# A change to a kernel

A Trainium2 kernel in Tile for eight cores. Each change is traced through the code before it is run; then its result is given, and at the end why.

## The inputs

The reference program's inputs, by name, type and shape, before any split over the cores:

~~~text
x: bfloat16 [4, 32, 32, 16]
L0_conv_M: bfloat16 [32, 32, 1, 32, 32, 1]
L0_conv_Wp: bfloat16 [32, 32, 1, 32, 32, 1]
L0_conv_G: bfloat16 [32, 32, 3, 3, 16, 16]
L1_conv_M: bfloat16 [32, 32, 1, 32, 32, 1]
L1_conv_Wp: bfloat16 [32, 32, 1, 32, 32, 1]
L1_conv_G: bfloat16 [32, 32, 3, 3, 16, 16]
L2_conv_M: bfloat16 [32, 32, 1, 32, 32, 1]
L2_conv_Wp: bfloat16 [32, 32, 1, 32, 32, 1]
L2_conv_G: bfloat16 [32, 32, 3, 3, 16, 16]
L3_conv_h0: bfloat16 [16, 16, 1, 1]
L3_conv_numerators: bfloat16 [4, 16, 16, 8, 8]
L3_conv_denumerator: bfloat16 [16, 16, 8, 8]
~~~

## The kernel

This version passes the check below.

~~~python
import numpy as np
import ml_dtypes
import concourse.bass as bass
import concourse.tile as tile
from concourse import mybir
BF = mybir.dt.bfloat16
F32 = mybir.dt.float32
ALU = mybir.AluOpType
AF = mybir.ActivationFunctionType
AX = mybir.AxisListType
ET = mybir.EngineType
EPS = 1e-5
CORES = ("core_a", "core_b", "hbm")
N_STAGES = 12
OFFS = (0, 1, 2, 3)
def input_shard_spec():
    spec = {}
    for l in range(3):
        spec[f"L{l}_conv_M"] = (CORES, None, None, None, None, None)
        spec[f"L{l}_conv_Wp"] = (CORES, None, None, None, None, None)
        spec[f"L{l}_conv_G"] = (CORES, None, None, None, None, None)
    spec["L3_conv_h0"] = (None, CORES, None, None)
    spec["L3_conv_numerators"] = (None, None, CORES, None, None)
    spec["L3_conv_denumerator"] = (None, CORES, None, None)
    return spec
def _tables():
    bf = ml_dtypes.bfloat16
    p = np.arange(128)
    t = {}
    t["ident"] = np.eye(128, dtype=np.float32).astype(bf)
    slot = np.where(p % 32 < 24, p % 32, 0)
    t["dmask"] = (slot[:, None] == np.arange(24)[None, :]).astype(np.float32)
    t["jf"] = np.concatenate(
        [p[:, None] // 16 == np.arange(8)[None, :], -1.0 * (p[:, None] % 16 == np.arange(16)[None, :])],
        axis=1).astype(np.float32)
    tt, c = (p // 16) % 2, p % 16
    gm = np.zeros((128, 2, 8), np.float32)
    gm[p, tt, c // 2] = 1.0
    t["gmask"] = gm.reshape(128, 16)
    same = (c[:, None] // 2 == c[None, :] // 2)
    t["gsum"] = (same / 2048.0).astype(np.float32)
    neg = np.zeros((4, 16, 32, 16), np.float32)
    for k in range(16):
        neg[:, k, :, k] = -1.0
    t["negi"] = neg.reshape(4, 16, 512).astype(bf)
    t["neg1"] = np.broadcast_to(-np.eye(16, dtype=np.float32).reshape(1, 256), (128, 256)).astype(bf)
    k1, k2 = np.meshgrid(np.arange(32), np.arange(17), indexing="ij")
    k1, k2 = k1.ravel().astype(np.float64), k2.ravel().astype(np.float64)
    tw = np.zeros((65, 2, 640), np.float64)
    w0 = 2 * np.pi / 32
    for s in range(8):
        for u in range(8):
            ph = w0 * (k1 * (s + 1) + k2 * (u + 1))
            tw[s * 8 + u, 0, :544] = np.cos(ph)
            tw[s * 8 + u, 1, :544] = -np.sin(ph)
    for s, u in [(0, j) for j in range(9)] + [(j, 0) for j in range(1, 9)]:
        ph = w0 * (k1 * s + k2 * u)
        tw[64, 0, :544] += np.cos(ph)
        tw[64, 1, :544] += -np.sin(ph)
    tw[64, 0, 544:] = 1.0
    tw = tw.reshape(65, 1280)
    hi = tw.astype(bf)
    t["tw"] = np.stack([hi, (tw - hi.astype(np.float64)).astype(bf)], axis=1).reshape(65, 2560)
    wk = np.where((k2 == 0) | (k2 == 16), 1.0, 2.0) / 1024.0
    s, u = np.meshgrid(np.arange(32), np.arange(32), indexing="ij")
    s, u = s.ravel(), u.ravel()
    ph = w0 * (k1[:, None] * s[None, :] + k2[:, None] * u[None, :])
    ic = np.zeros((2, 640, 1024), np.float64)
    ic[0, :544] = wk[:, None] * np.cos(ph)
    ic[1, :544] = -wk[:, None] * np.sin(ph)
    t["ic"] = ic.reshape(2, 5, 128, 1024).transpose(2, 1, 0, 3).reshape(128, 10240).astype(np.float32).astype(bf)
    u4, v = p // 32, p % 32
    sel = np.zeros((128, 8, 4, 4), np.float32)
    sel[p, v % 8, u4, v // 8] = 1.0
    t["sel"] = sel.reshape(128, 128).astype(bf)
    ri = np.zeros((8, 128, 4, 4, 32), np.float32)
    v8, i = p // 16, p % 16
    for r in range(8):
        for vb in range(4):
            for q in range(128):
                if i[q] // 2 == r:
                    ri[r, q, vb, i[q] % 2, vb * 8 + v8[q]] = 1.0
    t["ri"] = ri.reshape(8, 128, 512).astype(bf)
    return t
def kernel(tc, ins, outs):
    nc = tc.nc
    out = outs[0]
    tabs = {k: nc.inline_tensor(v, name=f"tab_{k}") for k, v in _tables().items()}
    hp = nc.dram_tensor("h_pad", [16, 2, 32, 64], BF)
    from contextlib import ExitStack
    with ExitStack() as es:
        ctx = es.enter_context
        cst = ctx(tc.sbuf_pool(name="cst", bufs=1))
        wk = ctx(tc.sbuf_pool(name="wk", bufs=2))
        dpool = ctx(tc.sbuf_pool(name="dpool", bufs=3))
        img = ctx(tc.sbuf_pool(name="img", bufs=2))
        psc = ctx(tc.psum_pool(name="psc", bufs=8))
        clk = {"pe": 0.0, "a": 0.0, "d": 0.0}
        freed = []
        def bank(shape, dt):
            if len(freed) >= 8:
                clk["pe"] = max(clk["pe"], freed[-8])
            freed.append(clk["pe"] + 700)
            return psc.tile(shape, dt, name="cv")
        def const(name, shape, dt, src, eng):
            tl = cst.tile(shape, dt, name=name)
            eng.dma_start(out=tl[:], in_=src)
            return tl
        X = [[cst.tile([128, 8, 16], BF, name=f"x_{l}_{b}") for b in range(4)] for l in range(3)]
        XO = [[cst.tile([128, 16], BF, name=f"xo_{l}_{b}") for b in range(4)] for l in range(3)]
        XT = [None] + [[cst.tile([128, 8, 128], BF, name=f"xt_{l}_{b}") for b in range(4)] for l in (1, 2)]
        XW = [[None] * 4 for l in range(3)]
        RX = [cst.tile([128, 8, 16], BF, name=f"rx_{b}") for b in range(4)]
        YL = cst.tile([64, 8, 32], BF, name="yl")
        x = ins["x"]
        def load_x(b, eng):
            eng.dma_start(out=X[0][b][:], in_=x[b].rearrange("(k u) v c -> (u v) k c", u=4))
        G = [cst.tile([128, 5, 512], BF, name=f"g_{l}") for l in range(3)]
        taps = {0: (0, 1), 1: (3, 4), 2: (6, 7), 3: (2, 5), 4: (8, None)}
        def load_g(l, engs):
            src = ins[f"L{l}_conv_G"].rearrange("r j h w c f -> r (h w c) j f")
            n = 0
            def go(out, in_):
                nonlocal n
                engs[n % len(engs)].dma_start(out=out, in_=in_)
                n += 1
            for r in range(4):
                lo = 32 * r
                dst = G[l][lo:lo + 32].rearrange("p k (j f) -> p k j f", f=16)
                for k in range(3):
                    go(dst[:, k], src[r, 48 * k:48 * k + 32])
                go(dst[0:16, 3], src[r, 32:48])
                go(dst[16:32, 3], src[r, 80:96])
                go(dst[0:16, 4], src[r, 128:144])
                go(G[l][lo + 16:lo + 32, 4, :], tabs["negi"][r])
        ones = cst.tile([128, 128], BF, name="ones")
        nc.vector.memset(ones[:], 1.0 / 2048)
        eps = cst.tile([128, 1], F32, name="eps")
        nc.vector.memset(eps[:], EPS)
        warm = cst.tile([128, 1], F32, name="warm")
        load_x(0, nc.sync)
        ident = const("ident", [128, 128], BF, tabs["ident"][:, :], nc.scalar)
        gnat = cst.tile([128, 10, 16, 16], BF, name="gnat")
        nc.sync.dma_start(
            out=gnat[:, 0:9].rearrange("p t c f -> p (t c f)"), in_=ins["L0_conv_G"].rearrange("r j h w c f -> (r j) (h w c f)"))
        nc.scalar.activation(warm[:], eps[:], AF.Sqrt)
        gmask = const("gmask", [128, 2, 8], F32, tabs["gmask"][:, :].rearrange("p (a g) -> p a g", a=2), nc.sync)
        nc.sync.dma_start(out=gnat[:, 9].rearrange("p c f -> p (c f)"), in_=tabs["neg1"][:, :])
        load_x(1, nc.sync)
        WN, MN, WT, MT, RS = {}, {}, {}, {}, {}
        WB = {}
        def load_wb(l, eng):
            WB[l] = wk.tile([128, 4, 1024], BF, name="wb")
            src = ins[f"L{l}_conv_Wp"].rearrange("i j a p q b -> i j (a p q b)")
            for r in range(4):
                eng.dma_start(out=WB[l][:, r, :], in_=src[r, 24:32].unsqueeze(1).to_broadcast([8, 16, 1024]))
        load_wb(0, nc.sync)
        def load_wm(l, eng):
            MN[l] = wk.tile([128, 1024], BF, name="mnat")
            WN[l] = wk.tile([128, 1024], BF, name="wnat")
            eng.dma_start(out=MN[l][:], in_=ins[f"L{l}_conv_M"].rearrange("i j a p q b -> (i j) (a p q b)"))
            eng.dma_start(out=WN[l][:], in_=ins[f"L{l}_conv_Wp"].rearrange("i j a p q b -> (i j) (a p q b)"))
        load_x(2, nc.sync)
        load_wm(0, nc.sync)
        load_x(3, nc.sync)
        pid = nc.sync.partition_id()
        for b in range(4):
            nc.sync.dma_start(
                out=XO[0][b][:], in_=x[b, bass.ds(pid * 4, 4)].rearrange("u v c -> (u v) c"))
        dmask = const("dmask", [128, 24], F32, tabs["dmask"][:, :], nc.sync)
        jf = const("jf", [128, 24], F32, tabs["jf"][:, :], nc.sync)
        WZ = [cst.tile([128, 8, 4, 32], BF, name=f"wz_{i}") for i in range(2)]
        FZ = [cst.tile([128, 4, 32], F32, name=f"fz_{i}") for i in range(2)]
        for z in WZ + FZ:
            nc.gpsimd.memset(z[:], 0.0)
        one1 = cst.tile([128, 1], BF, name="one1")
        nc.gpsimd.memset(one1[:], 1.0)
        Q = []
        for i in range(2):
            pair = []
            for h in range(2):
                q = cst.tile([128, 34, 34], BF, name=f"q_{i}_{h}")
                (nc.gpsimd if i else nc.vector).memset(q[:], 0.0)
                pair.append(q)
            Q.append(pair)
        SP = {}
        AD, IMG, R, D, ACC, ST, XD, F = {}, {}, {}, {}, {}, {}, {}, {}
        def use(eng, ns):
            k = "a" if eng is nc.scalar else "d" if eng is nc.vector else None
            if k:
                clk[k] = max(clk[k], clk["pe"]) + ns
        XZ = []
        def zeros_late():
            for b in range(4):
                if not b:
                    HS["hs"] = cst.tile([128, 8, 64], BF, name="hs")
                    nc.gpsimd.memset(HS["hs"][:], 0.0)
                z = cst.tile([128, 240], BF, name=f"xz_{b}")
                nc.gpsimd.memset(z[:], 0.0)
                XZ.append(z)
        def gturn(k):
            dst = G[0][:, k].bitcast(F32).rearrange("p (j f) -> p f j", f=8)
            t0, t1 = taps[k][0], taps[k][1] if taps[k][1] is not None else 9
            src = gnat[:].rearrange("p t c f -> p (t c f)").bitcast(F32).rearrange(
                "p (t c f) -> p f t c", c=16, f=8)[:, :, t0:t1 + 1:t1 - t0, :]
            nc.vector.transpose(dst, src)
        def warm_pe(n):
            junk = bank([128, 512], F32)
            for _ in range(n):
                nc.tensor.matmul(junk[:, 0:128], ones[:], ones[:], start=True, stop=True)
        def turn(l, which):
            nat = (MN if which == "m" else WN)[l]
            ps = bank([128, 8, 128], BF)
            for k in range(8):
                nc.tensor.transpose(ps[:, k, :], nat[:, 128 * k:128 * k + 128], ident[:])
            if which == "m":
                tl = wk.tile([128, 8, 128], BF, name="mt")
                MT[l] = tl
                nc.scalar.copy(tl[:], ps[:])
                use(nc.scalar, 1000)
            else:
                WT[l] = WZ[l % 2]
                nc.vector.tensor_copy(
                    WT[l][:, :, :, 0:24], ps[:].rearrange("p k (r j) -> p k r j", r=4)[:, :, :, 0:24])
                use(nc.vector, 600)
        def rowsum(l):
            ps = bank([128, 1], F32)
            for k in range(8):
                nc.tensor.matmul(ps[:], MT[l][:, k, :], one1[:], start=(k == 0), stop=(k == 7))
            RS[l] = wk.tile([128, 1], F32, name="rs")
            nc.scalar.copy(RS[l][:], ps[:])
        def square(l, b, eng):
            x2 = wk.tile([128, 128], BF, name="x2")
            xf = X[l][b][:].rearrange("p k c -> p (k c)")
            eng.tensor_tensor(out=x2[:], in0=xf, in1=xf, op=ALU.mult)
            ST[l, b] = [x2]
            use(eng, 400)
        def moments(l, b):
            x2 = ST[l, b][0]
            xf = X[l][b][:].rearrange("p k c -> p (k c)")
            ps = bank([128, 2, 128], F32)
            clk["pe"] += 300
            nc.tensor.matmul(ps[:, 0, :], ones[:], xf, start=True, stop=True)
            nc.tensor.matmul(ps[:, 1, :], ones[:], x2[:], start=True, stop=True)
            me = wk.tile([128, 2, 8], F32, name="me")
            nc.vector.tensor_reduce(
                out=me[:], in_=ps[:].rearrange("p q (k g e) -> p q g k e", k=8, g=8), axis=AX.XY, op=ALU.add)
            ST[l, b].append(me)
            use(nc.vector, 330)
        def variance(l, b, eng):
            me = ST[l, b][1]
            va = wk.tile([128, 8], F32, name="va")
            eng.tensor_tensor(out=va[:], in0=me[:, 0], in1=me[:, 0], op=ALU.mult)
            eng.tensor_tensor(out=va[:], in0=me[:, 1], in1=va[:], op=ALU.subtract)
            eng.tensor_scalar(out=va[:], in0=va[:], scalar1=0.0, scalar2=None, op0=ALU.max)
            ST[l, b].append(va)
        def root(l, b):
            sq = wk.tile([128, 8], F32, name="sq")
            nc.scalar.activation(sq[:], ST[l, b][2][:], AF.Sqrt, bias=eps[:])
            ST[l, b].append(sq)
            use(nc.scalar, 200)
        def affine(l, b, eng):
            _, me, _, sq = ST[l, b]
            ad = cst.tile([128, 2, 8], F32, name=f"ad_{l}_{b}")
            nc.vector.reciprocal(ad[:, 0], sq[:])
            nc.vector.scalar_tensor_tensor(
                out=ad[:, 1], in0=me[:, 0], scalar=-1.0, in1=ad[:, 0], op0=ALU.mult, op1=ALU.mult)
            AD[l, b] = ad
            use(nc.vector, 200)
            pr = wk.tile([128, 2, 2, 8], F32, name="pr")
            eng.tensor_tensor(
                out=pr[:], in0=ad[:].unsqueeze(2).to_broadcast([128, 2, 2, 8]),
                in1=gmask[:].unsqueeze(1).to_broadcast([128, 2, 2, 8]), op=ALU.mult)
            ST[l, b].append(pr)
        def columns(l, b):
            pr = ST[l, b][4]
            sd = wk.tile([128, 4], F32, name="sd")
            src = pr[:].rearrange("p a h g -> p (a h) g")
            nc.vector.tensor_reduce(out=sd[:], in_=src, axis=AX.X, op=ALU.add)
            ST[l, b].append(sd)
            use(nc.vector, 100)
        def widen(l, b, eng):
            xd = wk.tile([128, 8, 8, 16], BF, name="xd", bufs=3)
            eng.tensor_copy(xd[:], X[l][b][:].unsqueeze(2).to_broadcast([128, 8, 8, 16]))
            XD[l, b] = xd
            use(eng, 335)
        def planes(l, b, rows=((0, 32),)):
            sd = ST[l, b][5]
            pss = []
            for i in range(1 if b else 2):
                xd = XD[l, b]
                ps = bank([128, 32, 32], BF)
                for k in range(8):
                    nc.tensor.transpose(
                        ps[:, 4 * k:4 * k + 4, :].rearrange("p u v -> p (u v)"),
                        xd[:, k].rearrange("p a c -> p (a c)"), ident[:])
                pss.append(ps)
            q0, q1 = Q[(l * 4 + b) % 2]
            clk["pe"] += 700
            IMG[l, b] = [None] * 3
            for lo, hi in rows:
                nc.vector.tensor_scalar(
                    out=q1[:, 1 + lo:1 + hi, 1:33], in0=pss[0][:, lo:hi], scalar1=sd[:, 1:2], scalar2=sd[:, 3:4],
                    op0=ALU.mult, op1=ALU.add)
                use(nc.vector, 720)
                nc.scalar.activation(
                    q0[:, 1 + lo:1 + hi, 1:33], pss[-1][:, lo:hi], AF.Identity, bias=sd[:, 2:3], scale=sd[:, 0:1])
                clk["a"] = max(clk["a"], clk["d"])
                use(nc.scalar, 1100)
                yield
        def plane_of(l, b, half):
            sd = ST[l, b][5]
            src = XT[l][b][:].rearrange("p r (u v) -> p (r u) v", v=32)
            q = Q[(l * 4 + b) % 2][half]
            if half:
                nc.scalar.activation(
                    q[:, 1:33, 1:33], src, AF.Identity, bias=sd[:, 3:4], scale=sd[:, 1:2])
                use(nc.scalar, 1100)
            else:
                IMG[l, b] = [None] * 3
                nc.gpsimd.tensor_scalar(
                    out=q[:, 1:33, 1:33], in0=src, scalar1=sd[:, 0:1], scalar2=sd[:, 2:3],
                    op0=ALU.mult, op1=ALU.add)
        def planes_all(l, b):
            list(planes(l, b))
        def taps_of(l, b, n, eng, lo=0, hi=34):
            q0, q1 = Q[(l * 4 + b) % 2]
            rows = 34 if n == 0 else 32
            hi = min(hi, rows)
            if lo == 0:
                IMG[l, b][n] = img.tile([128, rows, 32], BF, name=f"i{n}")
            t = IMG[l, b][n]
            in0 = (q0[:, :, 0:32], q0[:, 0:32, 2:34], q0[:, 2:34, 2:34])[n]
            in1 = (q1[:, :, 1:33], q1[:, 1:33, 2:34], q1[:, 1:33, 1:33])[n]
            eng.tensor_tensor(out=t[:, lo:hi], in0=in0[:, lo:hi], in1=in1[:, lo:hi], op=ALU.add)
            use(eng, 20 * (hi - lo))
        def first(l, bs):
            n = len(bs)
            ps = bank([128, n, 16], F32)
            clk["pe"] += 200 * n
            for i, b in enumerate(bs):
                for k in range(8):
                    nc.tensor.matmul(ps[:, i], MT[l][:, k, :], X[l][b][:, k, :], start=(k == 0), stop=(k == 7))
            f = wk.tile([128, n, 8, 2], F32, name=f"f{n}", bufs=2)
            nc.scalar.copy(f[:].rearrange("p n g e -> p n (g e)"), ps[:])
            use(nc.scalar, 100)
            for i, b in enumerate(bs):
                F[l, b] = f[:, i]
        def first_end(l, b):
            f, ad = F[l, b], AD[l, b]
            sh = [128, 8, 2]
            nc.gpsimd.tensor_tensor(out=f, in0=f, in1=ad[:, 0].unsqueeze(2).to_broadcast(sh), op=ALU.mult)
            t = wk.tile([128, 8], F32, name="ft")
            nc.gpsimd.tensor_scalar(out=t[:], in0=ad[:, 1], scalar1=RS[l][:], scalar2=None, op0=ALU.mult)
            nc.gpsimd.tensor_tensor(out=f, in0=f, in1=t[:].unsqueeze(2).to_broadcast(sh), op=ALU.add)
            r = cst.tile([128, 16], F32, name=f"r_{l}_{b}")
            nc.gpsimd.tensor_tensor(out=r[:], in0=f.rearrange("p g e -> p (g e)"), in1=XO[l][b][:], op=ALU.add)
            R[l, b] = r
        def wpart(l, b, ks):
            if 0 in ks:
                ACC[l, b] = bank([128, 24, 16], F32)
            acc = ACC[l, b][:].rearrange("p j f -> p (j f)")
            for k in ks:
                if k == 7:
                    for r in range(4):
                        nc.tensor.matmul(
                            acc[32 * r:32 * r + 32, 0:16], FZ[b % 2][:, r, :], jf[:, 8:24],
                            start=False, stop=False, tile_position=(0, 32 * r))
                for r in range(4):
                    nc.tensor.matmul(
                        acc[32 * r:32 * r + 32, :], WT[l][:, k, r, :],
                        D[l, b, k // 4][:, r, 384 * (k % 4):384 * (k % 4) + 384],
                        start=(k == 0), stop=(k == 7), tile_position=(0, 32 * r))
            clk["pe"] += 197 * len(ks) + 330
        def fuse(l, b, eng):
            sp = SP[l, b]
            ss = wk.tile([128, 4], F32, name="ss")
            eng.tensor_tensor(out=ss[:], in0=sp[:, :, 0], in1=sp[:, :, 1], op=ALU.add)
            eng.tensor_tensor(
                out=FZ[b % 2][:, :, 24:32], in0=ss[:].unsqueeze(2).to_broadcast([128, 4, 8]),
                in1=jf[:, 0:8].unsqueeze(1).to_broadcast([128, 4, 8]), op=ALU.mult)
        def wend(l, b, fast):
            acc = ACC[l, b]
            xn = XO[l + 1][b][:] if l < 2 else XZ[b][:, 112:128]
            pr = wk.tile([128, 24, 16], F32, name="prod")
            mask = dmask[:].unsqueeze(2).to_broadcast([128, 24, 16])
            if fast:
                nc.vector.tensor_tensor(out=pr[:], in0=acc[:], in1=mask, op=ALU.mult)
                sec = wk.tile([128, 16], F32, name="sec")
                nc.vector.tensor_reduce(out=sec[:], in_=pr[:].rearrange("p j f -> p f j"), axis=AX.X, op=ALU.add)
                nc.vector.tensor_tensor(out=xn, in0=R[l, b][:], in1=sec[:], op=ALU.subtract)
            else:
                nc.scalar.copy(pr[:], acc[:])
                use(nc.scalar, 400)
                tt = nc.gpsimd.tensor_tensor
                tt(out=pr[:], in0=pr[:], in1=mask, op=ALU.mult)
                for n in (12, 6, 3):
                    tt(out=pr[:, 0:n], in0=pr[:, 0:n], in1=pr[:, n:2 * n], op=ALU.add)
                for n in (1, 2):
                    tt(out=pr[:, 0], in0=pr[:, 0], in1=pr[:, n], op=ALU.add)
                tt(out=xn, in0=R[l, b][:], in1=pr[:, 0], op=ALU.subtract)
            freed[-1] = max(freed[-1], clk["a"])
            if l < 2:
                share(X[l + 1][b], xn, sems[4 * l + b])
                xw = wk.tile([128, 8, 16], BF, name="xw")
                nc.gpsimd.tensor_copy(xw[:], xn.unsqueeze(1).to_broadcast([128, 8, 16]))
                XW[l + 1][b] = xw
        def turn_own(l, b):
            ps = bank([128, 128], BF)
            nc.tensor.transpose(ps[:], XW[l][b][:].rearrange("p a c -> p (a c)"), ident[:])
            xt = wk.tile([128, 128], BF, name="xto")
            nc.scalar.copy(xt[:], ps[:])
            use(nc.scalar, 250)
            share(XT[l][b], xt[:], sems[14 + 4 * (l - 1) + b])
        def share(dst, src, sem, pat="R p f -> S p R f"):
            inc = cc.remote_dma_broadcast_einops(dst[:], src, remote_sem=sem, repeat=pat)
            cc.wait_inc(sem, inc, acquire=[dst[:]])
        HS = {}
        def filt_load():
            HS["tw"] = const("tw", [65, 2, 2, 640], BF, tabs["tw"][:, :].rearrange("p (h a f) -> p h a f", h=2, a=2), nc.sync)
            HS["ic"] = const(
                "big", [128, 5, 2, 1024], BF, tabs["ic"][:, :].rearrange("p (q a f) -> p q a f", q=5, a=2), nc.sync)
            HS["sel"] = const("sel", [128, 8, 16], BF, tabs["sel"][:, :].rearrange("p (a f) -> p a f", a=8), nc.sync)
            HS["gsum"] = const("gsum", [128, 128], F32, tabs["gsum"][:, :], nc.sync)
            HS["ri"] = const(
                "ri", [128, 4, 128], BF, tabs["ri"][bass.ds(pid, 1)].rearrange("o p (a f) -> p (o a) f", a=4), nc.sync)
            nat = cst.tile([64, 64], BF, name="tapnat")
            nc.sync.dma_start(out=nat[0:32], in_=ins["L3_conv_denumerator"].rearrange("i j s t -> (i j) (s t)"))
            nc.sync.dma_start(out=nat[32:64], in_=ins["L3_conv_numerators"][0].rearrange("i j s t -> (i j) (s t)"))
            h0 = cst.tile([32, 1], BF, name="h0")
            nc.sync.dma_start(out=h0[:], in_=ins["L3_conv_h0"].rearrange("i j a b -> (i j) (a b)"))
            HS["nat"], HS["h0"] = nat, h0
        def filt_spec():
            tp = cst.tile([65, 64], BF, name="taps")
            nc.gpsimd.memset(tp[64:65, 0:32], 1.0)
            nc.gpsimd.memset(tp[64:65, 32:64], 0.0)
            ps = bank([64, 64], BF)
            nc.tensor.transpose(ps[:], HS["nat"][:], ident[0:64, 0:64])
            nc.scalar.copy(tp[0:64, :], ps[:])
            HS["tp"] = tp
        def filt_freq():
            tp = HS["tp"]
            sp = cst.tile([128, 5, 2, 64], F32, name="spec")
            for lo, hi in ((0, 4), (4, 5)):
                ps = bank([128, hi - lo, 2, 64], F32)
                for q in range(lo, hi):
                    for a in range(2):
                        for h in range(2):
                            nc.tensor.matmul(ps[:, q - lo, a, :], HS["tw"][:, h, a, 128 * q:128 * q + 128], tp[:],
                                             start=(h == 0), stop=(h == 1))
                nc.scalar.copy(sp[:, lo:hi], ps[:])
            ar, br = sp[:, :, 0, 0:32], sp[:, :, 0, 32:64]
            ai, bi = sp[:, :, 1, 0:32], sp[:, :, 1, 32:64]
            tt = nc.gpsimd.tensor_tensor
            t = [cst.tile([128, 5, 32], F32, name=f"ht{i}") for i in range(4)]
            tt(out=t[0][:], in0=ar, in1=ar, op=ALU.mult)
            tt(out=t[1][:], in0=ai, in1=ai, op=ALU.mult)
            tt(out=t[0][:], in0=t[0][:], in1=t[1][:], op=ALU.add)
            HS["fr"] = (ar, br, ai, bi, t)
        def filt_rec(q):
            t = HS["fr"][4]
            nc.vector.reciprocal(t[0][:, q], t[0][:, q])
        def filt_re():
            ar, br, ai, bi, t = HS["fr"]
            tt = nc.gpsimd.tensor_tensor
            hh = cst.tile([128, 5, 2, 32], BF, name="hh")
            tt(out=t[1][:], in0=br, in1=ar, op=ALU.mult)
            tt(out=t[2][:], in0=bi, in1=ai, op=ALU.mult)
            tt(out=t[1][:], in0=t[1][:], in1=t[2][:], op=ALU.add)
            tt(out=hh[:, :, 0, :], in0=t[1][:], in1=t[0][:], op=ALU.mult)
            HS["hh"] = hh
        def filt_im():
            ar, br, ai, bi, t = HS["fr"]
            tt = nc.gpsimd.tensor_tensor
            hh = HS["hh"]
            tt(out=t[2][:], in0=bi, in1=ar, op=ALU.mult)
            tt(out=t[3][:], in0=br, in1=ai, op=ALU.mult)
            tt(out=t[2][:], in0=t[2][:], in1=t[3][:], op=ALU.subtract)
            tt(out=hh[:, :, 1, :], in0=t[2][:], in1=t[0][:], op=ALU.mult)
        def filt_taps():
            ps = bank([128, 256], F32)
            n = 0
            for q in range(5):
                for a in range(2):
                    for g in range(4):
                        nc.tensor.matmul(
                            ps[32 * g:32 * g + 32, :], HS["hh"][:, q, a, :], HS["ic"][:, q, a, 256 * g:256 * g + 256],
                            start=(n == 0), stop=(n == 9), tile_position=(0, 32 * g))
                    n += 1
            hs = HS["hs"]
            nc.scalar.copy(hs[:, :, 32:64], ps[:].rearrange("p (u v) -> p u v", v=32))
            nc.vector.tensor_scalar(
                out=hs[0:32, 0, 32:33], in0=ps[0:32, 0:1], scalar1=HS["h0"][:], scalar2=None, op0=ALU.add)
            for g in range(4):
                nc.sync.dma_start(
                    out=hp[:, :, 8 * g:8 * g + 8, :].rearrange("i j u m -> (i j) u m"), in_=hs[32 * g:32 * g + 32])
            pw = cst.tile([128, 64, 56], BF, name="pw")
            for v8 in range(8):
                nc.sync.dma_start(
                    out=pw[16 * v8:16 * v8 + 16],
                    in_=hp[:, :, :, 8 - v8:64 - v8].rearrange("i j u m -> i (j u) m"))
            HS["pw"] = pw
        def filt_blocks(vb):
            if vb == 0:
                HS["p4"] = cst.tile([128, 4, 32, 2, 32], BF, name="big")
                HS["n3"] = cst.tile([128, 4, 4, 32], BF, name="n3")
            nc.gpsimd.tensor_copy(
                HS["p4"][:, vb].rearrange("p u j t -> p j u t"),
                HS["pw"][:, :, 24 - 8 * vb:56 - 8 * vb].rearrange("p (j u) t -> p j u t", j=2))
        def spread(b):
            ps = bank([128, 16], F32)
            for rho in range(8):
                nc.tensor.matmul(
                    ps[:], XZ[b][:, 112 - 16 * rho:240 - 16 * rho], HS["sel"][:, rho, :],
                    start=(rho == 0), stop=(rho == 7))
            xs = cst.tile([128, 16], BF, name=f"xs_{b}")
            nc.scalar.copy(xs[:], ps[:])
            use(nc.scalar, 200)
            share(RX[b], xs[:], sems[8 + b])
        def sums(b):
            s3 = cst.tile([128, 2], F32, name=f"s3_{b}")
            xf = RX[b][:].rearrange("p r f -> p (r f)")
            junk = wk.tile([128, 128], BF, name="junk")
            nc.scalar.activation(junk[:], xf, AF.Square, accum_out=s3[:, 1:2])
            nc.vector.tensor_reduce(out=s3[:, 0:1], in_=xf, axis=AX.X, op=ALU.add)
            use(nc.scalar, 400)
            use(nc.vector, 200)
            HS["s3", b] = s3
        def group(b):
            ps = bank([128, 2], F32)
            nc.tensor.matmul(ps[:], HS["gsum"][:], HS["s3", b][:], start=True, stop=True)
            me = cst.tile([128, 2], F32, name=f"me3_{b}")
            nc.vector.tensor_copy(me[:], ps[:])
            va = cst.tile([128, 2], F32, name=f"va3_{b}")
            nc.vector.tensor_scalar(
                out=va[:, 0:1], in0=me[:, 0:1], scalar1=me[:, 0:1], scalar2=me[:, 1:2], op0=ALU.mult, op1=ALU.min)
            nc.vector.tensor_scalar(out=va[:, 1:2], in0=me[:, 1:2], scalar1=EPS, scalar2=None, op0=ALU.add)
            sq = cst.tile([128, 1], F32, name=f"sq3_{b}")
            nc.scalar.activation(sq[:], va[:, 0:1], AF.Sqrt, bias=va[:, 1:2], scale=-1.0)
            HS["g3", b] = (me, sq)
            use(nc.scalar, 200)
            use(nc.vector, 250)
        def norm(b):
            me, sq = HS["g3", b]
            ad = cst.tile([128, 2], F32, name=f"ad3_{b}")
            nc.vector.reciprocal(ad[:, 0:1], sq[:])
            nc.vector.tensor_scalar(
                out=ad[:, 1:2], in0=me[:, 0:1], scalar1=ad[:, 0:1], scalar2=-1.0, op0=ALU.mult, op1=ALU.mult)
            src = RX[b][:].rearrange("p r (u w) -> p w (r u)", w=4)
            nc.vector.tensor_scalar(
                out=HS["n3"][:, :, b, :], in0=src, scalar1=ad[:, 0:1], scalar2=ad[:, 1:2], op0=ALU.mult, op1=ALU.add)
            use(nc.vector, 400)
        def last(lo, hi, sem):
            nb = hi - lo
            y = bank([128, nb, 32], F32)
            for w in range(4):
                for b in range(lo, hi):
                    nc.tensor.matmul(
                        y[:, b - lo, :], HS["ri"][:, w, :], RX[b][:].rearrange("p r (u w) -> p w (r u)", w=4)[:, w],
                        start=(w == 0 and b == lo), stop=False)
            for m in range(16):
                for w in range(4):
                    nc.tensor.matmul(
                        y[:, :, 2 * m:32], HS["p4"][:, w, 2 * m:2 * m + 2].rearrange("p d j t -> p (d j t)"),
                        HS["n3"][:, w, lo:hi, 0:32 - 2 * m], start=False, stop=(m == 15 and w == 3))
            yh = cst.tile([64, nb, 33], F32, name=f"yh_{lo}")
            nc.gpsimd.memset(yh[:], 0.0)
            nc.scalar.copy(yh[:, :, 1:33], y[64:128])
            ys = cst.tile([64, nb, 32], BF, name=f"ys_{lo}")
            nc.vector.tensor_tensor(out=ys[:], in0=y[0:64], in1=yh[:, :, 0:32], op=ALU.add)
            if nb == 1:
                dst, src, pat = YL, ys[:, 0, :], "R p f -> S p R f"
            else:
                dst, src, pat = YA3, ys[:], "R p b f -> S p R b f"
            share(dst, src, sem, pat)
        def store(b):
            o = wk.tile([32, 32, 8, 2], BF, name="osb", bufs=4)
            for h in range(2):
                z = bank([32, 4, 64], BF)
                for r in range(4):
                    src = YL[:, 4 * h + r, :] if b == 3 else YA3[:, 4 * h + r, b, :]
                    nc.tensor.transpose(z[:, r, :], src, ident[0:64, 0:64])
                dst, src = o[:, :, 4 * h:4 * h + 4, :], z[:].rearrange("s r (j t) -> s t r j", j=2)
                if h:
                    nc.scalar.copy(dst, src)
                else:
                    nc.vector.tensor_copy(dst, src)
            nc.sync.dma_start(out=out[b].rearrange("s t c -> s (t c)"), in_=o[:].rearrange("s t r j -> s (t r j)"))
        YA3 = cst.tile([64, 8, 3, 32], BF, name="ya3")
        bufs_in = [X[l][b][:] for l in range(1, 3) for b in range(4)] + [XT[l][b][:] for l in (1, 2) for b in range(4)] + [RX[b][:] for b in range(4)] + [YA3[:], YL[:]]
        with tc.collective(replica_groups=[list(range(8))], shared_outs=bufs_in, sems=22) as cc:
            with tc.manual_schedule(engines={ET.PE, ET.Activation, ET.DVE, ET.Pool}):
                sems = list(cc.sems)
                vec, pool = nc.vector, nc.gpsimd
                warm_pe(14)
                square(0, 0, vec)
                widen(0, 0, vec)
                moments(0, 0)
                warm_pe(12)
                variance(0, 0, vec)
                root(0, 0)
                gturn(0)
                affine(0, 0, vec)
                columns(0, 0)
                pl = planes(0, 0, ((0, 18), (18, 32)))
                next(pl)
                warm_pe(18)
                widen(0, 1, pool)
                square(0, 1, pool)
                square(0, 2, pool)
                gturn(1)
                taps_of(0, 0, 0, vec, 0, 19)
                gturn(2)
                taps_of(0, 0, 1, vec, 0, 18)
                gturn(3)
                taps_of(0, 0, 2, vec, 0, 17)
                gturn(4)
                list(pl)
                taps_of(0, 0, 2, pool, 17, 34)
                taps_of(0, 0, 0, vec, 19, 34)
                taps_of(0, 0, 1, vec, 18, 34)
                moments(0, 1)
                variance(0, 1, pool)
                clk["d"] = 3000
                hooks = {}
                def at(st, chunk, fn, *a):
                    hooks.setdefault(8 * st + chunk, []).append((fn, a))
                for st in range(N_STAGES):
                    l, b = divmod(st, 4)
                    l2, b2 = divmod(st + 2, 4)
                    l1, b1 = divmod(st + 1, 4)
                    l0, b0 = divmod(st - 1, 4)
                    prep2 = l2 < 3
                    c1 = 1 if st else 3
                    if st:
                        at(st, 1, fuse, l0, b0, pool)
                    if prep2 and st:
                        at(st, 0, square, l2, b2, pool)
                    if l1 == 0:
                        at(st, c1, planes_all, l1, b1)
                    elif l1 < 3:
                        at(st, 0, plane_of, l1, b1, 0)
                        at(st, 1, plane_of, l1, b1, 1)
                    if st >= 2 and st - 2 < 8:
                        at(st, 1, turn_own, (st - 2) // 4 + 1, b2)
                    if prep2:
                        at(st, c1, moments, l2, b2)
                    if 0 < l1 < 3:
                        at(st, 1, taps_of, l1, b1, 0, vec)
                        at(st, 1, taps_of, l1, b1, 1, vec)
                    if prep2:
                        if l2 < 3 and st:
                            at(st, 1, first, l2, [b2] if st > 1 else [0, 1, 2, 3])
                        at(st, c1, variance, l2, b2, pool)
                    if st:
                        at(st, 1, wpart, l0, b0, range(8))
                        if st == 1:
                            at(st, 1, first_end, 0, 0)
                        at(st, 1, wend, l0, b0, st == N_STAGES - 1)
                    if l1 < 3:
                        if not l1:
                            at(st, c1 + 1, taps_of, l1, b1, 0, vec)
                            at(st, c1 + 2, taps_of, l1, b1, 1, vec)
                    if prep2:
                        at(st, c1 + 1, root, l2, b2)
                        at(st, 4 if st else 5, affine, l2, b2, pool)
                    if l1 < 3:
                        at(st, 4, taps_of, l1, b1, 2, pool)
                    if prep2:
                        at(st, 6, columns, l2, b2)
                        if l2 < 3:
                            if l2 == 0:
                                at(st, 6, widen, l2, b2, vec)
                            if st:
                                at(st, 7, first_end, l2, b2)
                            if st == 1:
                                at(st, 2, first_end, l2, 1)
                                at(st, 3, first_end, l2, 2)
                at(0, 3, turn, 0, "w")
                at(0, 6, turn, 0, "m")
                at(0, 1, root, 0, 1)
                at(0, 2, affine, 0, 1, pool)
                hooks[8 * 0 + 3].insert(0, (columns, (0, 1)))
                hooks[8 * 1 + 1].insert(1, (rowsum, (0,)))
                for l in (1, 2):
                    at(4 * l - 4, 2, load_g, l, [nc.sync])
                    at(4 * l - 4, 2, load_wm, l, nc.sync)
                    at(4 * l - 2, 2, load_wb, l, nc.sync)
                    hooks[8 * (4 * l - 3) + 1].insert(2, (turn, (l, "m")))
                    hooks[8 * (4 * l - 2) + 1].insert(1, (rowsum, (l,)))
                    hooks[8 * (4 * l) + 1].insert(1, (turn, (l, "w")))
                at(1, 2, filt_load)
                at(1, 5, zeros_late)
                at(3, 5, filt_spec)
                at(4, 5, filt_freq)
                for q in range(5):
                    at(5, 2 + q, filt_rec, q)
                at(5, 7, filt_re)
                at(6, 3, filt_im)
                at(7, 1, filt_taps)
                for st, chunk, vb in ((9, 5, 0), (10, 5, 1), (11, 2, 2), (11, 4, 3)):
                    at(st, chunk, filt_blocks, vb)
                hooks[8 * 10 + 1].insert(1, (spread, (0,)))
                hooks[8 * 11 + 1].insert(0, (spread, (1,)))
                at(10, 7, sums, 0)
                hooks[8 * 11 + 1].insert(0, (group, (0,)))
                at(11, 2, norm, 0)
                at(11, 4, spread, 2)
                at(11, 5, sums, 1)
                at(11, 6, sums, 2)
                at(11, 7, group, 1)
                at(11, 7, group, 2)
                at(11, 7, wpart, 2, 3, range(0, 5))
                hooks[8 * 11 + 7].append((norm, (1,)))
                hooks[8 * 11 + 7].append((norm, (2,)))
                ps_of, slot_of = {}, {}
                def own_unit(r, n):
                    return r if n // 4 < 2 * N_STAGES - 1 else min(r, 2)
                fused_at = sorted(5 * n + 4 + OFFS[r] for r in range(4) for n in range(8 * N_STAGES)
                                  if n % 4 == own_unit(r, n))
                total = 8 * N_STAGES
                for t in range(5 * total + max(OFFS)):
                    if t % 5 == 0:
                        for fn, a in hooks.pop(t // 5, []):
                            fn(*a)
                    for r in range(4):
                        tau = t - OFFS[r]
                        if not 0 <= tau < 5 * total:
                            continue
                        n, k = divmod(tau, 5)
                        st, u = divmod(n, 8)
                        l, b = divmod(st, 4)
                        h, u = divmod(u, 4)
                        fused = u == own_unit(r, n)
                        u -= u > own_unit(r, n)
                        if k == 0:
                            ps_of[r] = bank([128, 512], F32)
                            slot_of[r] = len(freed) - 1
                            if r == 0 and n % 4 == 0:
                                D[l, b, h] = dpool.tile([128, 4, 1536], BF, name="d")
                                if h == 0:
                                    SP[l, b] = wk.tile([128, 4, 2], F32, name="sp", bufs=3)
                        ps = ps_of[r]
                        im = IMG[l, b][max(0, k - 2)][32 * r:32 * r + 32]
                        dy = k if k < 3 else 0
                        g = G[l][32 * r:32 * r + 32, k, :]
                        if fused:
                            nc.tensor.matmul(
                                ps[:], g[:, 384:512],
                                im[:, 16 * h + dy:16 * h + dy + 16, :].rearrange("p u v -> p (u v)"),
                                start=(k == 0), stop=(k == 4), tile_position=(32 * r, 0))
                        else:
                            for c in range(4):
                                lo, hi = max(512 * u, 384 * c), min(512 * u + 512, 384 * c + 384)
                                if lo < hi:
                                    y = 16 * h + 4 * c + dy
                                    nc.tensor.matmul(
                                        ps[:, lo - 512 * u:hi - 512 * u],
                                        im[:, y:y + 4, :].rearrange("p u v -> p (u v)"),
                                        g[:, lo - 384 * c:hi - 384 * c],
                                        start=(k == 0 and lo == 512 * u),
                                        stop=(k == 4 and hi == 512 * u + 512), tile_position=(32 * r, 0))
                        if k == 4 and fused:
                            junk = wk.tile([128, 512], BF, name="fj")
                            nc.vector.scalar_tensor_tensor(
                                out=junk[:], in0=ps[:], scalar=0.0, in1=WB[l][:, r, 512 * h:512 * h + 512],
                                op0=ALU.min, op1=ALU.mult, accum_out=SP[l, b][:, r, h:h + 1])
                            clk["d"] = max(clk["d"], clk["pe"] + 330) + 602
                            freed[slot_of[r]] = clk["d"] + 60
                        elif k == 4:
                            d = D[l, b, h][:, r, 512 * u:512 * u + 512]
                            now = clk["pe"] + 330
                            while fused_at and fused_at[0] < t:
                                fused_at.pop(0)
                            due = now + 263 * (fused_at[0] - t) if fused_at else 1e12
                            done = max(clk["d"], now) + 598
                            if done + max(0, done - due) < max(clk["a"], now) + 478:
                                clk["d"] = max(clk["d"], now) + 598
                                freed[slot_of[r]] = clk["d"] + 60
                                nc.vector.tensor_scalar(
                                    out=d, in0=ps[:], scalar1=-1.0, scalar2=0.0, op0=ALU.mult, op1=ALU.max)
                            else:
                                clk["a"] = max(clk["a"], now) + 478
                                freed[slot_of[r]] = clk["a"] + 60
                                nc.scalar.activation(d, ps[:], AF.Relu, scale=-1.0)
                    clk["pe"] += 263
                fuse(2, 3, vec)
                wpart(2, 3, range(5, 8))
                wend(2, 3, True)
                spread(3)
                last(0, 3, sems[12])
                sums(3)
                group(3)
                norm(3)
                last(3, 4, sems[13])
                for b in range(4):
                    store(b)
~~~

## The check

Each version is built for the chip and then run in the instruction-level simulator with its race detector on. The run must end, and the outputs must be finite and agree with the reference within bounds. A version can fail by a data race, a semaphore race, a deadlock, NaN or inf, wrong values, a read of memory that it has not written, or a refusal by the build. The simulator fills memory that was never written with NaN and refuses most reads of bytes that still belong to an earlier tile. Tile gives a tile its slot at its first write; tiles of one tag take their slots in the order in which the code first writes them, while other ready work may be reordered; a deadlock over slots is found when the kernel is built.

## Change 1, to the kernel above

~~~diff
--- before.py
+++ after.py
@@ -94,14 +94,14 @@
         wk = ctx(tc.sbuf_pool(name="wk", bufs=2))
         dpool = ctx(tc.sbuf_pool(name="dpool", bufs=3))
         img = ctx(tc.sbuf_pool(name="img", bufs=2))
-        psc = ctx(tc.psum_pool(name="psc", bufs=8))
+        psc = ctx(tc.psum_pool(name="psc", bufs=1))
         clk = {"pe": 0.0, "a": 0.0, "d": 0.0}
         freed = []
         def bank(shape, dt):
             if len(freed) >= 8:
                 clk["pe"] = max(clk["pe"], freed[-8])
             freed.append(clk["pe"] + 700)
-            return psc.tile(shape, dt, name="cv")
+            return psc.tile(shape, dt, name=f"cv{len(freed) % 8}")
         def const(name, shape, dt, src, eng):
             tl = cst.tile(shape, dt, name=name)
             eng.dma_start(out=tl[:], in_=src)
~~~

### Trace

1. The diff has one pool and two hunk lines.
- `psc` goes from `bufs=8` to `bufs=1`.
- `bank()` names its tile `f"cv{len(freed) % 8}"` instead of `"cv"`, after the append. That gives eight tags, one slot each, visited in strict rotation by call count. No semaphore, shape or index changes.

2. Does PSUM still fit? Each tile is at most 2 KiB per partition: `[128, 512]` F32 is 2048 bytes, `[128, 8, 128]` BF 2048, `[128, 4, 2, 64]` F32 2048, `[128, 24, 16]` F32 1536. Eight tags of one bank make eight banks, and the Trainium skill's PSUM page gives eight. Mixed shapes and dtypes under one name already occurred under `cv`. Names act as tags elsewhere too, as with the two `"big"` tiles. Space closes.

3. What changes in slot choice? Before, a new tile could take any of eight slots that was free. Now call number m can take only the slot of call m-8. A tile whose last access stands in the code after the eighth later call's first write therefore blocks that write. The question is whether any tile lives that long, counted in `bank()` calls.

4. Prologue. `planes(0, 0, ...)` allocates two banks, pauses at `yield`, and `list(pl)` reads rows 18 to 32 later. Between them stands only `warm_pe(18)`, one call. That lifetime is short. `moments`, `turn` and `rowsum` read their bank within the same function. These close.

5. Unit tiles in the loop. `ps_of[r] = bank(...)` runs at `k == 0`, t = 5n + r; evacuation runs at `k == 4`, t = 5n + 4 + r. For r = 0, three calls (r = 1, 2, 3) intervene and the hooks come afterwards. For r = 1, r = 2 and r = 3 of the same n come next, then all H hook calls at t = 5(n+1), then r = 0 of n+1. Eight calls arise inside the lifetime once 3 + H reaches 8, so H of 5 or more matters; H of 6 puts the eighth call inside the hooks themselves.

6. First trips: hooks at (0, 3) are `columns`, `planes_all(0,1)` (one bank, as b is 1), `moments`, `variance` and `turn(0,"w")`. H is 3, so r = 1 sees six calls. This closes.

7. Chunk 1 of stage 1 is hooks[9], run at t = 45. In order after the inserts: `fuse`, `rowsum(0)`, `turn(1,"m")`, `planes_all(0,2)`, `moments(0,3)`, `first(0,[0,1,2,3])`, `variance`, `wpart(0,0)`, `first_end`, `wend`. The calls are `rowsum`, `turn`, `planes`, `moments`, `first` and `wpart`: H is 6.

8. With unit n = 8, let r = 1's call at t = 41 be i. Then r = 2 at t = 42 is i+1, r = 3 at t = 43 is i+2, `rowsum` i+3, `turn` i+4, `planes` i+5, `moments` i+6, `first` i+7, `wpart` i+8. So `ACC[0,0]` has the same tag as r = 1's open tile.

9. Is that tile finished by then? At t = 45, r = 1 has tau = 44 = 5·8 + 4, so k = 4. Its closing matmuls and its evacuation are emitted in the r loop, after the hooks of t = 45. `wpart`'s first matmul needs that slot, and the slot is released only after those later instructions.

10. Can the k = 4 matmuls go ahead? The section is under `tc.manual_schedule(engines={ET.PE, ...})`, which by its name keeps PE in code order; the lines implementing it are left out. On that reading `wpart` heads the PE queue, waiting on work queued behind it. The Trainium skill's TensorE page says matmuls start and complete in program order, so the chip does not rescue it. In the original, finished hook tiles returned slots and only three unit tiles stayed open.

11. Other places. (2, 1) has `rowsum(1)`, `planes_all`, `turn_own`, `moments`, `first` and `wpart`: again 6. At the end, `wpart(2, 3, range(0, 5))` opens its tile at t = 475; only four unit calls follow before `wpart(2, 3, range(5, 8))`, which closes.

12. Forecast: the first certain fault is the slot cycle at t = 45, on the tag shared by r = 1's unit tile and `ACC[0,0]`. It should be found while the kernel is built. It fails to pass only if PE order follows the code, which the manual schedule indicates.

Verdict before the run: it deadlocks (chance of passing: 8 in 100).

### Result

The version deadlocked.

~~~text
concourse.bass_interp.DeadlockException: Deadlock detected!
Tile cv5_896 (needed by I-897, InstMatmult from kernel.py::370) is waiting for a slot of tag 'cv5' (without tag= or offset=, a tile's tag is its name) of pool 'psc' (bufs=1); all of that tag's slots are held by cv5_783.
Tile wb_3473 (needed by I-3474, InstDMACopy from kernel.py::156) is waiting for a slot of tag 'wb' (without tag= or offset=, a tile's tag is its name) of pool 'wk' (bufs=2); all of that tag's slots are held by wb_1518, wb_164.
If the tiles on a line above must be live at the same time, raise bufs= for their tag or give some of them another tag.
Core 0, ins I-898, InstMatmult from kernel.py::370 deadlocked waiting for instruction I-897, InstMatmult from kernel.py::370 to start in instruction I-898
Core 0, ins I-899, InstMatmult from kernel.py::370 deadlocked waiting for instruction I-898, InstMatmult from kernel.py::370 to start in instruction I-899
Core 0, ins I-901, InstMatmult from kernel.py::370 deadlocked waiting for instruction I-900, InstMatmult from kernels/tile_own_0
~~~

## Trying a fix

Steps 8 to 10 found it. The 45th `bank()` call is r = 1's tile (`cv5_783`), and the 53rd is `ACC[0,0]` (`cv5_896`), needed by I-897 in `wpart`. The `wb` line follows from the stall. Unit tiles open across hooks can be given tags that no hook call takes.

~~~diff
--- before.py
+++ after.py
@@ -98,9 +98,9 @@
         clk = {"pe": 0.0, "a": 0.0, "d": 0.0}
         freed = []
-        def bank(shape, dt):
+        def bank(shape, dt, row=None):
             if len(freed) >= 8:
                 clk["pe"] = max(clk["pe"], freed[-8])
             freed.append(clk["pe"] + 700)
-            return psc.tile(shape, dt, name=f"cv{len(freed) % 8}")
+            return psc.tile(shape, dt, name=f"cv{4 + len(freed) % 4 if row is None else row}")
         def const(name, shape, dt, src, eng):
             tl = cst.tile(shape, dt, name=name)
@@ -735,5 +735,5 @@
                         u -= u > own_unit(r, n)
                         if k == 0:
-                            ps_of[r] = bank([128, 512], F32)
+                            ps_of[r] = bank([128, 512], F32, r)
                             slot_of[r] = len(freed) - 1
                             if r == 0 and n % 4 == 0:
~~~

Row r's tile closes at t = 5n + 4 + r, one step before its tag is wanted again. The other calls rotate over four tags: the two banks of `planes(0, 0)` differ from the `warm_pe(18)` bank, and no hook-type call falls between the halves of `wpart(2, 3)`. Eight tags of one bank still fill PSUM exactly. Engine choices keep the same `freed` arithmetic. The remaining risk is an unseen ordering fault that the deadlock hid, which looks small. Chance of passing: 93 in 100.

The patched version passed the check.

The run confirms the repair for the check; it was not run on a chip. The patch cures the fault: unit tiles keep `cv0` to `cv3`, other calls rotate over `cv4` to `cv7`, which also covers step 11's place. It gives up the single eight-way rotation: a row's next tile waits for the evacuation of that row's previous tile. The `freed[-8]` lines, left unmended, still model eight banks in turn.

## Why change 1 failed

The message gives the deciding rule: with `bufs=1`, a second tile of a tag waits until the first is released. Release follows the last access, here queued behind the blocked write. Before the change, `bufs=8` let a new `cv` tile take any free slot, so tiles opened and finished inside the hooks returned theirs while the unit tiles stayed open.

On a chip. The build stops while the instructions are being ordered, so no program exists and nothing reaches a chip.

The trace in hindsight. The forecast was right, with the right cause; steps 5 and 7 to 10 decided it, and they hold. The trace did not work out the absolute tag number.

Step 10 rested on left-out lines, reading `manual_schedule` by its name. The deadlock, and the message's matmuls that each wait for the one before to start, agree with that reading. Step 11's count of six at (2, 1) recounts correctly, but the build stopped earlier, so the failing version did not reach that place.

To carry over. When a shared tag with several slots is split into one-slot tags used in fixed rotation, count the allocations made between a tile's first write and its last access in code order, hook calls included. A count that reaches the rotation length is a deadlock when a fixed engine order queues that last access, or work it needs, behind the blocked write.
